# Splitting the softmax-denominator reciprocal in the attention stage into four column quarters spread over later slots of the Vector engine's schedule

A Trainium2 kernel in raw Bass, reviewed for correctness before it was run.

## The reference

~~~python
import numpy as np
import jax
import jax.numpy as jnp
def _softmax(x, axis=-1):
    return jax.nn.softmax(x, axis=axis)
def _gelu(x):
    return jax.nn.gelu(x, approximate=True)
def _silu(x):
    return jax.nn.silu(x)
def _sigmoid(x):
    return jax.nn.sigmoid(x)
def _layernorm(x, axis=-1, eps=1e-05):
    m = jnp.mean(x, axis=axis, keepdims=True)
    v = jnp.var(x, axis=axis, keepdims=True)
    return (x - m) / jnp.sqrt(v + eps)
def _scatter_add(tgt, idx, src, axis=0):
    return tgt.at[idx].add(src)
def _segment_sum(src, seg, n):
    return jax.ops.segment_sum(src, seg, n)
kernel_name = 'mk_seq_preln_d1_jaxref_r4_e8a406'
def setup_inputs(seed: int=0):
    np.random.seed(seed)
    _w = jnp.asarray
    def _L0_attn_setup():
        import jax, jax.numpy as jnp
        import numpy as np
        EPS = 1e-10
        def scores_dtype(x):
            return x.dtype
        key = jax.random.key(seed)
        ks = jax.random.split(key, 5)
        B, S, D, N, H = (2, 512, 256, 16, 64)
        init_range = 0.02
        residual = jax.random.normal(ks[0], (B, S, D), dtype=jnp.float32)
        W_key = jax.random.normal(ks[1], (N, D, H), dtype=jnp.float32) * init_range
        W_query = jax.random.normal(ks[2], (N, D, H), dtype=jnp.float32) * init_range
        W_values = jax.random.normal(ks[3], (N, D, H), dtype=jnp.float32) * init_range
        W_output = jax.random.normal(ks[4], (N, H, D), dtype=jnp.float32) * init_range
        return {'residual': residual, 'W_key': W_key, 'W_query': W_query, 'W_values': W_values, 'W_output': W_output, 'Bias_key': jnp.zeros((N, H), jnp.float32), 'Bias_query': jnp.zeros((N, H), jnp.float32), 'Bias_values': jnp.zeros((N, H), jnp.float32), 'Bias_output': jnp.zeros((D,), jnp.float32)}
    _L0_attn_in = _L0_attn_setup()
    def _L0_ffn_setup():
        import jax, jax.numpy as jnp
        import numpy as np
        GROUP = 16
        EPS = 1e-05
        def _dequant(q, scale):
            w = q.astype(jnp.float32) / 7.5 - 1.0
            return w * jnp.repeat(scale, GROUP, axis=1)
        def _qlora_linear(x, q, scale, bias, la, lb):
            w = _dequant(q, scale)
            base = jnp.einsum('btd,od->bto', x, w) + bias
            lora = jnp.einsum('btr,or->bto', jnp.einsum('btd,rd->btr', x, la), lb)
            return base + lora
        def _layernorm(x, g, b):
            mu = jnp.mean(x, axis=-1, keepdims=True)
            var = jnp.mean(jnp.square(x - mu), axis=-1, keepdims=True)
            return (x - mu) * jax.lax.rsqrt(var + EPS) * g + b
        key = jax.random.key(seed)
        ks = jax.random.split(key, 6)
        D, R, B, T = (256, 32, 8, 1024)
        x = jax.random.normal(ks[0], (B, T, D), dtype=jnp.float32)
        qweights = jax.random.randint(ks[1], (6, D, D), 0, 16, dtype=jnp.int32)
        scales = jax.random.uniform(ks[2], (6, D, D // GROUP), dtype=jnp.float32)
        biases = jax.random.normal(ks[3], (6, D), dtype=jnp.float32) * 0.02
        lora_a = jax.random.normal(ks[4], (6, R, D), dtype=jnp.float32) * 0.02
        lora_b = jax.random.normal(ks[5], (6, D, R), dtype=jnp.float32) * 0.02
        ln_gamma = jnp.ones((3, D), dtype=jnp.float32)
        ln_beta = jnp.zeros((3, D), dtype=jnp.float32)
        return {'x': x, 'qweights': qweights, 'scales': scales, 'biases': biases, 'lora_a': lora_a, 'lora_b': lora_b, 'ln_gamma': ln_gamma, 'ln_beta': ln_beta}
    _L0_ffn_in = _L0_ffn_setup()
    _d = {'L0_attn_residual': _L0_attn_in['residual'], 'L0_attn_W_key': _L0_attn_in['W_key'], 'L0_attn_W_query': _L0_attn_in['W_query'], 'L0_attn_W_values': _L0_attn_in['W_values'], 'L0_attn_W_output': _L0_attn_in['W_output'], 'L0_attn_Bias_key': _L0_attn_in['Bias_key'], 'L0_attn_Bias_query': _L0_attn_in['Bias_query'], 'L0_attn_Bias_values': _L0_attn_in['Bias_values'], 'L0_attn_Bias_output': _L0_attn_in['Bias_output'], 'L0_ffn_qweights': _L0_ffn_in['qweights'], 'L0_ffn_scales': _L0_ffn_in['scales'], 'L0_ffn_biases': _L0_ffn_in['biases'], 'L0_ffn_lora_a': _L0_ffn_in['lora_a'], 'L0_ffn_lora_b': _L0_ffn_in['lora_b'], 'L0_ffn_ln_gamma': _L0_ffn_in['ln_gamma'], 'L0_ffn_ln_beta': _L0_ffn_in['ln_beta']}
    _x0 = _d['L0_attn_residual']
    _d['L0_attn_residual'] = jax.random.normal(jax.random.fold_in(jax.random.key(seed), 1), (2, 2048, 256), dtype=_x0.dtype)
    del _x0
    return _d
def reference(L0_attn_residual, L0_attn_W_key, L0_attn_W_query, L0_attn_W_values, L0_attn_W_output, L0_attn_Bias_key, L0_attn_Bias_query, L0_attn_Bias_values, L0_attn_Bias_output, L0_ffn_qweights, L0_ffn_scales, L0_ffn_biases, L0_ffn_lora_a, L0_ffn_lora_b, L0_ffn_ln_gamma, L0_ffn_ln_beta):
    def _L0_attn_ref(residual, W_key, W_query, W_values, W_output, Bias_key, Bias_query, Bias_values, Bias_output):
        import jax, jax.numpy as jnp
        import numpy as np
        EPS = 1e-10
        def scores_dtype(x):
            return x.dtype
        B, S, D = residual.shape
        N, _, H = W_key.shape
        keys = jnp.einsum('bse,neh->bsnh', residual, W_key) + Bias_key
        queries = jnp.einsum('bse,neh->bsnh', residual, W_query) + Bias_query
        values = jnp.einsum('bse,neh->bsnh', residual, W_values) + Bias_values
        scores = jnp.einsum('bknh,bqnh->bnqk', keys, queries) / jnp.sqrt(jnp.asarray(H, scores_dtype(residual)))
        q_idx = jnp.arange(S)[:, None]
        k_idx = jnp.arange(S)[None, :]
        causal_mask = q_idx < k_idx
        scores = jnp.where(causal_mask[None, None, :, :], jnp.asarray(EPS, scores.dtype), scores)
        probs = jax.nn.softmax(scores, axis=3)
        weighted = jnp.einsum('bnqk,bknh->bqnh', probs, values)
        out = jnp.einsum('bqnh,nhe->bqe', weighted, W_output) + Bias_output
        return out
    def _L0_ffn_ref(x, qweights, scales, biases, lora_a, lora_b, ln_gamma, ln_beta):
        import jax, jax.numpy as jnp
        import numpy as np
        GROUP = 16
        EPS = 1e-05
        def _dequant(q, scale):
            w = q.astype(jnp.float32) / 7.5 - 1.0
            return w * jnp.repeat(scale, GROUP, axis=1)
        def _qlora_linear(x, q, scale, bias, la, lb):
            w = _dequant(q, scale)
            base = jnp.einsum('btd,od->bto', x, w) + bias
            lora = jnp.einsum('btr,or->bto', jnp.einsum('btd,rd->btr', x, la), lb)
            return base + lora
        def _layernorm(x, g, b):
            mu = jnp.mean(x, axis=-1, keepdims=True)
            var = jnp.mean(jnp.square(x - mu), axis=-1, keepdims=True)
            return (x - mu) * jax.lax.rsqrt(var + EPS) * g + b
        h = x
        for blk in range(3):
            i0, i1 = (2 * blk, 2 * blk + 1)
            y = _qlora_linear(h, qweights[i0], scales[i0], biases[i0], lora_a[i0], lora_b[i0])
            y = _layernorm(y, ln_gamma[blk], ln_beta[blk])
            y = jax.nn.gelu(y, approximate=False)
            y = _qlora_linear(y, qweights[i1], scales[i1], biases[i1], lora_a[i1], lora_b[i1])
            h = y + h
        return h
    x = L0_attn_residual
    x = x + _L0_attn_ref(_layernorm(x, axis=-1), L0_attn_W_key, L0_attn_W_query, L0_attn_W_values, L0_attn_W_output, L0_attn_Bias_key, L0_attn_Bias_query, L0_attn_Bias_values, L0_attn_Bias_output)
    x = x + _L0_ffn_ref(_layernorm(x, axis=-1), L0_ffn_qweights, L0_ffn_scales, L0_ffn_biases, L0_ffn_lora_a, L0_ffn_lora_b, L0_ffn_ln_gamma, L0_ffn_ln_beta)
    return x
_drawn_inputs = setup_inputs
def setup_inputs(seed=0):
    import zlib
    import numpy as np
    out = dict(_drawn_inputs(seed))
    spreads = {'L0_attn_Bias_key': (0.0, 2.0),
     'L0_attn_Bias_query': (0.0, 0.8),
     'L0_attn_Bias_values': (0.0, 0.1),
     'L0_attn_Bias_output': (0.0, 0.1),
     'L0_ffn_ln_gamma': (1.0, 0.2),
     'L0_ffn_ln_beta': (0.0, 0.1)}
    factors = {'L0_attn_W_key': 8.0,
     'L0_attn_W_query': 8.0,
     'L0_attn_W_values': 8.0,
     'L0_ffn_biases': 7.861,
     'L0_ffn_lora_a': 4.789,
     'L0_ffn_lora_b': 4.694}
    for name, (base, spread) in spreads.items():
        noise = np.random.default_rng([zlib.crc32(name.encode()), seed]).standard_normal(out[name].shape)
        drawn = base * np.exp(spread * noise) if base else spread * noise
        out[name] = jnp.asarray(drawn.astype(out[name].dtype))
    for name, factor in factors.items():
        out[name] = (out[name] * factor).astype(out[name].dtype)
    return out
~~~

## The kernel before

This version passed the check below.

Parts that the change does not touch are left out, as marked.

~~~python
from contextlib import ExitStack
import numpy as np
import concourse.bass as bass
from concourse import mybir
F32 = mybir.dt.float32
F32R = mybir.dt.float32r
BF16 = mybir.dt.bfloat16
I32 = mybir.dt.int32
ALU = mybir.AluOpType
ACT = mybir.ActivationFunctionType
AX = mybir.AxisListType
P = 128
CH = 512
SCORE_SCALE = 0.125
MASKED_RAW = 8e-10
MASKED = 1e-10
NEVER = -1e30
LN_EPS = 1e-5
START = 1
def start_counts(nc, sems):
    with nc.Block() as block:
        @block.sync
# ... lines 23 to 25 left out
def layernorm_and_weights(nc, x, qweights, scales, lora_a, lora_b, xnt, wt):
    n_layers, _, D = qweights.shape
    R = lora_a.shape[1]
# ... lines 29 to 31 left out
    with ExitStack() as ctx:
        def sb(name, shape, dt=F32):
            return ctx.enter_context(nc.sbuf_tensor(name, shape, dt))
        sems = []
        def sem(name):
            sems.append(ctx.enter_context(nc.semaphore(name)))
# ... lines 38 to 56 left out
        ps_w = ctx.enter_context(nc.psum_tensor("a_ps_w", [P, 2, halves * D], F32))
        ps_b = ctx.enter_context(nc.psum_tensor("a_ps_b", [P, CH], F32))
        ps_x = ctx.enter_context(nc.psum_tensor("a_ps_x", [P, 2, halves, CH], F32))
# ... lines 60 to 79 left out
        with nc.Block() as block:
# ... lines 81 to 143 left out
            def _(pe):
# ... lines 145 to 155 left out
                for l in range(n_layers):
                    if l >= 2:
                        pe.wait_ge(wt_ready, START + l - 1)
                    for s in range(halves):
                        for h in range(halves):
                            at = s * D + h * P
                            pe.matmul(ps_w[:, l % 2, at:at + P], w_deq[:, l, h, s * P:(s + 1) * P], ident[:, :],
                                      start=(s == 0 and h == 0), stop=False, skip_group_check=True)
                    if l + 1 < n_layers:
                        turn_lora_b(l + 1)
                    pe.wait_ge(lbt_ready, START + l + 1)
                    for s in range(halves):
                        mm = pe.matmul(ps_w[:, l % 2, s * D:(s + 1) * D], la_in[:, l, s * P:(s + 1) * P],
                                       lbt[:, l % 2], start=False, stop=True, skip_group_check=True)
                    mm.then_inc(w_summed, 1)
                with pe.Fori(0, n_chunks // 2) as i:
                    for b in range(2):
                        pe.wait_ge(xn_done, START + 2 * i + b + 1)
                        pe.wait_ge(xt_ready, START + 2 * i)
                        for s in range(halves):
                            for t in range(4):
                                mm = pe.transpose(ps_x[:, b, s, t * P:(t + 1) * P],
                                                  xn[:, b, t, s * P:(s + 1) * P], ident[:, :])
                        mm.then_inc(x_turned, 1)
            @block.scalar
            def _(act):
                def take_lora_b(l):
                    act.wait_ge(lb_turned, START + l + 1)
                    if l >= 2:
                        act.wait_ge(w_summed, START + l - 1)
                    nc.scalar.copy(lbt[:, l % 2], ps_b[0:R, 0:D]).then_inc(lbt_ready, 1)
                take_lora_b(0)
                for l in range(n_layers):
                    if l + 1 < n_layers:
                        take_lora_b(l + 1)
                    act.wait_ge(w_summed, START + l + 1)
                    nc.scalar.copy(w_t[:, l], ps_w[:, l % 2]).then_inc(wt_ready, 1)
                with act.Fori(0, n_chunks // 2) as i:
                    for b in range(2):
                        act.wait_ge(x_turned, START + 2 * i + b + 1)
                        act.wait_ge(xt_stored[b], START + 16 * i)
                        nc.scalar.copy(xt[:, b], ps_x[:, b]).then_inc(xt_ready, 1)
def tiles_of(group):
    order = [1, 2, 3, 0] if group == 3 else list(range(group + 1))
    out = []
    for chunk in order:
        for half in range(2):
            tile, at = [], 0
            for r in (2 * half, 2 * half + 1):
                q0 = 128 * r if chunk == group else 0
                w = CH - q0
                if at and at + w > CH:
                    at = CH
                tile.append((4 * chunk + r, q0, w, at))
                at += w
            out.append(tile)
    return out
GROUPS = [3, 2, 1, 0]
TILES = [(g, tile) for g in GROUPS for tile in tiles_of(g)]
NT = len(TILES)
FIRST_TILE = {g: min(t for t in range(NT) if TILES[t][0] == g) for g in GROUPS}
LAST_TILE = {g: max(t for t in range(NT) if TILES[t][0] == g) for g in GROUPS}
SLOTS = 6 * NT
NP_SLOTS = 3
def pool_ops_before(t):
    n = 0
    for k in range(min(t, LAST_TILE[1] + 1)):
        n += 2 if k == FIRST_TILE[TILES[k][0]] else 4
    return n
POOL_OPS = pool_ops_before(NT)
def slot_user_before(t):
    if t >= NP_SLOTS:
        return 0, t - NP_SLOTS
    return 1, max(k for k in range(NT) if k % NP_SLOTS == t % NP_SLOTS)
MAX_UNITS = [(h, qb, u, min(CH, 128 * (qb + 1) - CH * u))
             for c in GROUPS for qb in range(4 * c + 3, 4 * c - 1, -1) for u in range(c + 1) for h in range(2)]
NMAX = len(MAX_UNITS)
NPROJ = 12
PROJ_SLOT = [3 * u for u in range(NPROJ)]
MAX_SLOT = 37
LAST_MAX = {c: max(v for v in range(NMAX) if MAX_UNITS[v][1] // 4 == c) for c in GROUPS}
FIN = [("bc", 3, 30), ("vt", 3, 50), ("den", 3, 62), ("bc", 2, 66), ("mt", 3, 72), ("vt", 2, 86),
       ("mt", 2, 96), ("den", 2, 98), ("bc", 1, 101), ("vt", 1, 110), ("mt", 1, 112), ("den", 1, 116),
       ("bc", 0, 118), ("mt", 0, 119), ("den", 0, SLOTS), ("vt", 0, SLOTS)]
NFIN = len(FIN)
FIN_FIRST = [("mt", 3), ("mt", 2), ("mt", 1), ("mt", 0), ("vt", 3), ("vt", 2), ("vt", 1), ("vt", 0)]
NFIRST = len(FIN_FIRST)
def attention(nc, xnt, w_qkv, b_qkv, ot):
    n_chunks, _, halves, _ = xnt.shape
    n_b = n_chunks // 4
    n_pairs = w_qkv[0].shape[0] // 2
    N = n_b * n_pairs
    S = 4 * CH
    with ExitStack() as ctx:
        def sb(name, shape, dt=F32):
            return ctx.enter_context(nc.sbuf_tensor(name, shape, dt))
        sems = []
        def sem(name):
            sems.append(ctx.enter_context(nc.semaphore(name)))
            return sems[-1]
        ident = sb("ident", [P, P])
        ident_bf = sb("ident_bf", [P, P], BF16)
        never_above = sb("never_above", [P, P], BF16)
        mask_q = sb("mask_q", [P, CH])
        ones64 = sb("ones64", [P, 64])
        ones_row = sb("ones_row", [P, CH], BF16)
        select = sb("select", [P, 2, P], F32R)
        keys_after = sb("keys_after", [P, CH])
        masked_bias = sb("masked_bias", [P, 1])
        w_in = sb("w_in", [P, halves, 3, P])
        bias = sb("bias", [P, 3])
        xs = sb("xs", [P, 2, halves, CH])
        hi = [sb(f"hi_{m}", [P, S], F32R) for m in "qk"]
# ... lines 269 to 289 left out
        num = sb("num", [P, CH])
        den = sb("den", [P, CH])
        o_out = sb("o_out", [P, 2, CH])
        ps_s = ctx.enter_context(nc.psum_tensor("ps_s", [P, 2, 2 * CH], F32))
        ps_bg = ctx.enter_context(nc.psum_tensor("ps_bg", [P, 2, CH], F32))
        ps_o = ctx.enter_context(nc.psum_tensor("ps_o", [P, CH], F32))
        ps_fin = ctx.enter_context(nc.psum_tensor("ps_fin", [P, CH], F32))
# ... lines 297 to 299 left out
        consts = sem("consts")
        counted = sem("counted")
        w_loaded = sem("w_loaded")
        xs_loaded = [sem(f"xs_loaded{b}") for b in range(2)]
# ... lines 304 to 312 left out
        fin_written = sem("fin_written")
        fin_read = sem("fin_read")
        s_ready = sem("s_ready")
        p_ready = sem("p_ready")
# ... lines 317 to 325 left out
        def cols(c):
            return slice(CH * c, CH * (c + 1))
        def fin_before(i, k):
            return NFIN * i + NFIRST + k
        def fin_index(kind, c):
            return [e[:2] for e in FIN].index((kind, c))
        start_counts(nc, sems)
        with nc.Block() as block:
            @block.sync
            def _(sp):
# ... lines 336 to 349 left out
                def install(j, c):
                    sp.wait_ge(proj_read, START + NPROJ * (j + 1))
                    for h in range(2):
                        own = slice(64 * h, 64 * h + 64)
                        for dst, rows, src in ((qq[h], slice(0, 64), hi[0]), (qq[h], slice(64, 128), lo[0]),
                                               (qm[h], slice(0, 64), hi[0]), (kk[h], slice(0, 64), hi[1]),
                                               (kk[h], slice(64, 128), hi[1]), (kl[h], slice(0, 64), lo[1])):
                            sp.dma_start(dst[rows, cols(c)].bitcast(F32), src[own, cols(c)].bitcast(F32)
                                         ).then_inc(stack_in[c], 16)
                def install_max(c, written):
                    sp.wait_ge(fin_read, START + written)
                    for h in range(2):
                        for r in range(4):
                            at = CH * c + P * r
                            sp.dma_start(qm[h][64:65, at:at + P].bitcast(F32),
                                         m_row[4 * h + r:4 * h + r + 1, c, :].bitcast(F32)).then_inc(row_in[c], 16)
                load_weights(0)
# ... lines 367 to 372 left out
                for c in range(2):
                    load_x(1, c)
                for k, (kind, c) in enumerate(FIN_FIRST):
                    if kind == "mt":
                        install_max(c, k + 1)
                with sp.Fori(0, N) as i:
# ... lines 379 to 383 left out
                    for c in GROUPS:
                        sp.wait_ge(pv_done, START + NT * i + LAST_TILE[c] + 1)
                        install(i + 1, c)
                        install_max(c, fin_before(i, fin_index("mt", c)) + 1)
                        sp.wait_ge(o_ready, START + 4 * i + (3 - c) + 1)
                        sp.dma_start(ot[i // n_pairs, i % n_pairs, 3 - c], o_out[:, c % 2]).then_inc(o_stored[c % 2], 16)
# ... lines 390 to 397 left out
            def _(pool):
# ... lines 399 to 408 left out
                g.affine_select(out=tri, in_=tri, compare_op=ALU.is_ge, fill=NEVER,
                                base=0, pattern=[[-1, P]], channel_multiplier=1).then_inc(shaped, 1)
                pool.wait_ge(counted, START + 1)
                for h in range(2):
                    col = partial[:, h, 15, 4:5]
                    g.affine_select(out=col, in_=col, compare_op=ALU.not_equal, fill=NEVER,
                                    base=-(P - 1), pattern=[[0, 1]], channel_multiplier=1).then_inc(shaped, 1)
                with pool.Fori(0, N) as i:
                    n = 0
                    for t in range(LAST_TILE[1] + 1):
                        group, tile = TILES[t]
                        pool.wait_ge(p_ready, START + 2 * NT * i + 2 * t + 2)
                        if t == FIRST_TILE[group]:
                            if group == 1:
                                pool.wait_ge(fin_written, START + fin_before(i, fin_index("den", 3)) + 1)
                            else:
                                pool.wait_ge(fin_written, START + fin_before(i, 0))
                            for h in range(2):
                                pr = probs[h][:, t % NP_SLOTS]
                                g.tensor_tensor(acc[h][:, group % 2, :], pr[:, 0:CH], pr[:, CH:2 * CH], ALU.add).then_inc(added, 1)
                            n += 2
                            continue
                        for kb, q0, w, at in tile:
                            for h in range(2):
                                pool.wait_ge(added, START + POOL_OPS * i + n - 1)
                                g.tensor_tensor(acc[h][:, group % 2, q0:q0 + w], acc[h][:, group % 2, q0:q0 + w],
                                                probs[h][:, t % NP_SLOTS, at:at + w], ALU.add).then_inc(added, 1)
                                n += 1
            @block.tensor
            def _(pe):
# ... lines 439 to 461 left out
                def turn_max(j, c, before):
                    pe.wait_ge(max_ready, START + 4 * j + (3 - c) + 1)
                    pe.wait_ge(fin_read, START + before)
                    pe.matmul(ps_fin[0:8, 0:P], neg_max[:, c, :], ident[:, :],
                              start=True, stop=True).then_inc(fin_written, 1)
                def turn_values(c, before):
                    pe.wait_ge(fin_read, START + before)
                    for r in range(4):
                        mm = pe.transpose(ps_fin[:, r * P:(r + 1) * P], vt[:, CH * c + r * P:CH * c + (r + 1) * P],
                                          ident[:, :])
                    mm.then_inc(fin_written, 1)
                def spread_max(group, before):
                    pe.wait_ge(fin_read, START + before)
                    for h in range(2):
                        mm = pe.matmul(ps_fin[:, :], select[:, h, :], qm[h][:, cols(group)],
                                       start=(h == 0), stop=(h == 1))
                    mm.then_inc(fin_written, 1)
                def denominators(i, group, before):
                    pe.wait_ge(fin_read, START + before)
                    if group:
                        pe.wait_ge(added, START + POOL_OPS * i + pool_ops_before(LAST_TILE[group] + 1))
# ... lines 483 to 485 left out
                    else:
                        for t in range(FIRST_TILE[0], NT):
                            for kb, q0, w, at in TILES[t][1]:
                                for h in range(2):
                                    mm = pe.matmul(ps_fin[64 * h:64 * h + 64, q0:q0 + w], ones64[:, :],
                                                   probs[h][:, t % NP_SLOTS, at:at + w],
                                                   start=(kb == 0), stop=(kb == 3), skip_group_check=True)
                    mm.then_inc(fin_written, 1)
                def scores_wait(i, t, h):
                    group, tile = TILES[t]
                    if h == 0 and t == FIRST_TILE[group]:
                        pe.wait_ge(row_in[group], START + 128 * (i + 1))
                    if h == 0 and t == 0:
                        for c in (3, 2, 1):
                            pe.wait_ge(stack_in[c], START + 192 * (i + 1))
                    if h == 0 and t == LAST_TILE[3] - 1:
                        pe.wait_ge(stack_in[0], START + 192 * (i + 1))
                def scores(t, h, n):
                    group, tile = TILES[t]
                    kb, q0, w, at = tile[n]
                    q = slice(CH * group + q0, CH * (group + 1))
                    diagonal = kb // 4 == group
                    out = ps_s[:, h, at:at + w]
                    pe.matmul(out, kk[h][:, kb * P:(kb + 1) * P], qq[h][:, q], start=True, stop=False,
                              skip_group_check=True)
                    mm = pe.matmul(out, kl[h][:, kb * P:(kb + 1) * P], qm[h][:, q], start=False,
                                   stop=not diagonal, skip_group_check=True)
                    if diagonal:
                        mm = pe.matmul(ps_s[:, h, at:at + P], ident_bf[:, :], never_above[:, :], start=False,
                                       stop=True, skip_group_check=True)
                    if n == 1:
                        mm.then_inc(s_ready, 1)
                def weighted(i, t, n):
                    group, tile = TILES[t]
                    kb, q0, w, at = tile[n]
                    if n == 0:
                        pe.wait_ge(p_ready, START + 2 * NT * i + 2 * t + 2)
                        if t == FIRST_TILE[group]:
                            pe.wait_ge(num_ready, START + 4 * i + (3 - group))
                    first = t == FIRST_TILE[group] and n == 0
                    last = t == LAST_TILE[group] and n == 1
                    for h in range(2):
                        mm = pe.matmul(ps_o[64 * h:64 * h + 64, q0:q0 + w], v[:, kb, 64 * h:64 * h + 64],
                                       probs[h][:, t % NP_SLOTS, at:at + w], start=first, stop=last,
                                       skip_group_check=True)
                    if n == 1:
                        mm.then_inc(pv_done, 1)
                def between(i, n):
# ... lines 534 to 536 left out
                    if MAX_SLOT <= n < MAX_SLOT + NMAX:
                        max_unit(i + 1, n - MAX_SLOT)
                    for k, (kind, c, at) in enumerate(FIN):
                        if at != n:
                            continue
                        before = fin_before(i, k)
                        if kind == "bc":
                            spread_max(c, before)
                        elif kind == "vt":
                            turn_values(c, before)
                        elif kind == "den":
                            denominators(i, c, before)
                        else:
# ... lines 550 to 553 left out
                for n in range(NMAX):
                    max_unit(0, n)
                for k, (kind, c) in enumerate(FIN_FIRST):
                    if kind == "mt":
                        turn_max(0, c, k)
                    else:
# ... lines 560 to 564 left out
                with pe.Fori(0, N) as i:
                    for t in range(NT):
# ... lines 567 to 573 left out
                        for n in range(2):
                            weighted(i, t, n)
                            between(i, 6 * t + 4 + n)
                    between(i, SLOTS)
            @block.scalar
            def _(act):
                def high(j, u):
# ... lines 581 to 585 left out
                    nc.scalar.activation(hi[m][:, cols(c)], ps_bg[:, u % 2, :], ACT.Identity,
                                         bias=bias[:, m:m + 1]).then_inc(hi_ready, 1)
                def evacuate(j, kind, c, written):
                    act.wait_ge(fin_written, START + written)
                    if kind == "vt":
                        nc.scalar.copy(v[:, 4 * c:4 * c + 4, :].rearrange("p b h -> p (b h)"), ps_fin[:, :]
                                       ).then_inc(fin_read, 1)
                    elif kind == "mt":
                        act.wait_ge(row_in[c], START + 128 * j)
                        nc.scalar.copy(m_row[:, c, :], ps_fin[0:8, 0:P]).then_inc(fin_read, 1)
                def masked_weight(i, group, written):
                    act.wait_ge(fin_written, START + written)
                    act.wait_ge(step, START + 3 * (4 * i + 3 - group))
                    nc.scalar.activation(e0[:, :], ps_fin[:, :], ACT.Exp, bias=masked_bias[:, 0:1],
                                         scale=SCORE_SCALE).then_inc(fin_read, 1)
                act.wait_ge(w_loaded, START + 144)
                for u in range(NPROJ):
                    high(0, u)
                act.wait_ge(consts, START + 1)
                for k, (kind, c) in enumerate(FIN_FIRST):
                    evacuate(0, kind, c, k + 1)
                with act.Fori(0, N) as i:
                    for t in range(NT):
                        group, tile = TILES[t]
                        width = tile[1][3] + tile[1][2]
                        for h in range(2):
                            act.wait_ge(s_ready, START + 2 * NT * i + 2 * t + h + 1)
                            if h == 0:
                                ago, k = slot_user_before(t)
                                if ago == 0:
                                    act.wait_ge(pv_done, START + NT * i + k + 1)
                                if ago == 0 and k <= LAST_TILE[1]:
                                    act.wait_ge(added, START + POOL_OPS * i + pool_ops_before(k + 1))
                                if ago == 1:
                                    act.wait_ge(fin_written, START + fin_before(i, 0))
                                    act.wait_ge(added, START + POOL_OPS * i)
                            nc.scalar.activation(probs[h][:, t % NP_SLOTS, 0:width], ps_s[:, h, 0:width], ACT.Exp,
                                                 scale=SCORE_SCALE).then_inc(p_ready, 1)
                        for n in range(6 * t, 6 * t + 6 + (t == NT - 1)):
                            for u in range(NPROJ):
                                if PROJ_SLOT[u] == n:
                                    high(i + 1, u)
                            for k, (kind, c, at) in enumerate(FIN):
                                if at == n:
                                    if kind == "bc":
                                        masked_weight(i, c, fin_before(i, k) + 1)
                                    elif kind != "den":
                                        evacuate(i + 1, kind, c, fin_before(i, k) + 1)
            @block.vector
            def _(dve):
# ... lines 636 to 642 left out
                        return
                    dve.wait_ge(hi_ready, START + 8 * j + 2 * c + m + 1)
                    e.scalar_tensor_tensor(lo[m][:, cols(c)], ps_bg[:, u % 2, :], bias[:, m:m + 1],
                                           hi[m][:, cols(c)].bitcast(F32), ALU.add, ALU.subtract
                                           ).then_inc(proj_read, 1)
                    if m == 0:
                        for h in range(2):
                            own = slice(64 * h, 64 * h + 64)
                            e.tensor_copy(q_pad[h][own, cols(c)], hi[0][own, cols(c)].bitcast(F32))
                    else:
                        e.tensor_copy(k_bf[:, cols(c)], hi[1][:, cols(c)].bitcast(F32)).then_inc(bf_ready, 1)
                def take_max(j, n):
                    h, qb, u, w = MAX_UNITS[n]
                    dve.wait_ge(max_scores, START + NMAX * j + n + 1)
                    if u == qb // 4:
                        e.memset(wait_here[:, n % 4:n % 4 + 1], 0.0)
                    to = partial[:, h, qb, u:u + 1]
                    if u == qb // 4:
                        e.tensor_tensor_reduce(junk[:, n % 2, 0:w], ps_bg[:, n % 2, 0:w], mask_q[:, CH - w:CH], 1.0,
                                               3 * NEVER, ALU.add, ALU.max, to).then_inc(max_read, 1)
                    else:
                        e.reduce_max(to, ps_bg[:, n % 2, 0:w], AX.X).then_inc(max_read, 1)
                    c = qb // 4
                    if n == LAST_MAX[c]:
                        dve.wait_ge(max_read, START + NMAX * j + n + 1)
                        e.tensor_reduce(neg_max[:, c, :].rearrange("p (h r) -> p h r", h=2),
                                        partial[:, :, 4 * c:4 * c + 4, :], AX.X, ALU.max,
                                        negate=True).then_inc(max_ready, 1)
                def scan(j, c):
                    e.tensor_tensor_scan(out=v_sum[:, cols(c)], data0=ones_row[:, :], data1=vt[:, cols(c)],
                                         initial=0.0, op0=ALU.mult, op1=ALU.add).then_inc(sums_ready, 1)
                    dve.wait_ge(sums_ready, START + 4 * j + (3 - c) + 1)
                    if c < 3:
                        dve.wait_ge(tail_ready, START + 4 * j + (3 - c))
                    e.tensor_tensor(v_tail[:, c:c + 1], v_tail[:, c + 1:c + 2], v_sum[:, CH * c + CH - 1:CH * c + CH],
                                    ALU.add).then_inc(tail_ready, 1)
                def masked_part(i, group, read):
                    dve.wait_ge(fin_read, START + read)
                    base = 3 * (4 * i + 3 - group)
                    dve.wait_ge(tail_ready, START + 4 * (i + 1))
                    e.tensor_scalar(e0[:, :], e0[:, :], 1.0, None, ALU.min).then_inc(step, 1)
                    dve.wait_ge(step, START + base + 1)
                    e.scalar_tensor_tensor(masked_num[:, :], v_sum[:, cols(group)], v_tail[:, group:group + 1],
                                           e0[:, :], ALU.subtract, ALU.mult).then_inc(step, 1)
                    e.scalar_tensor_tensor(masked_den[:, :], keys_after[:, :], float(CH * (3 - group)),
                                           e0[:, :], ALU.add, ALU.mult).then_inc(step, 1)
                def take_numerator(i, group):
                    dve.wait_ge(pv_done, START + NT * i + LAST_TILE[group] + 1)
                    dve.wait_ge(step, START + 3 * (4 * i + 3 - group) + 2)
                    e.tensor_tensor(num[:, :], ps_o[:, :], masked_num[:, :], ALU.subtract).then_inc(num_ready, 1)
                def normalise(i, group, written):
                    n = 4 * i + 3 - group
                    dve.wait_ge(fin_written, START + written)
                    dve.wait_ge(step, START + 3 * n + 3)
                    e.tensor_tensor(den[:, :], ps_fin[:, :], masked_den[:, :], ALU.add).then_inc(fin_read, 1)
                    dve.wait_ge(fin_read, START + written)
                    e.reciprocal(den[:, :], den[:, :]).then_inc(counted, 1)
                    dve.wait_ge(counted, START + 1 + n + 1)
                    dve.wait_ge(num_ready, START + n + 1)
                    dve.wait_ge(o_stored[group % 2], START + 16 * (2 * i + (3 - group) // 2))
                    e.tensor_tensor(o_out[:, group % 2, :], num[:, :], den[:, :], ALU.mult).then_inc(o_ready, 1)
                e.memset(partial[:, :, :, 0:4], 3 * NEVER)
                e.memset(partial[:, :, :, 4:5], MASKED_RAW)
                e.memset(ones_row[:, :], 1.0).then_inc(counted, 1)
                for h in range(2):
                    e.memset(q_pad[h][:, :], 0.0)
                    e.memset(qm[h][64:128, :].bitcast(F32), 0.0)
                    e.memset(kl[h][64:128, :].bitcast(F32), 0.0)
                    e.memset(select[:, h, :].bitcast(F32), 0.0)
                e.memset(ones64[:, :], 1.0)
                e.memset(v_tail[:, :], 0.0)
                e.memset(masked_bias[:, :], MASKED)
                e.memset(neg_max[:, :, :], 0.0).then_inc(set_up, 1)
                dve.wait_ge(set_up, START + 1)
                for h in range(2):
                    e.memset(kl[h][64:65, :].bitcast(F32), 1.0)
                    e.memset(select[64:65, h, 64 * h:64 * h + 64].bitcast(F32), 1.0)
                dve.wait_ge(counted, START + 1)
                e.tensor_tensor_scan(out=num[:, :], data0=ones_row[:, :], data1=ones_row[:, :], initial=0.0,
                                     op0=ALU.mult, op1=ALU.add).then_inc(set_up, 1)
                dve.wait_ge(set_up, START + 2)
                dve.wait_ge(shaped, START + 6)
                e.tensor_scalar(keys_after[:, :], num[:, :], -1.0, float(CH), ALU.mult, ALU.add).then_inc(consts, 1)
                dve.wait_ge(consts, START + 1)
                dve.wait_ge(w_loaded, START + 144)
                for u in range(NPROJ):
                    low(0, u)
                for n in range(NMAX):
                    take_max(0, n)
                for c in GROUPS:
                    scan(0, c)
                with dve.Fori(0, N) as i:
                    for n in range(SLOTS + 1):
                        for g in (3, 2, 1):
                            if n == 6 * (LAST_TILE[g] + 1):
                                take_numerator(i, g)
                        for u in range(NPROJ):
                            if PROJ_SLOT[u] == n:
                                low(i + 1, u)
                        if MAX_SLOT <= n < MAX_SLOT + NMAX:
                            take_max(i + 1, n - MAX_SLOT)
                        for k, (kind, c, at) in enumerate(FIN):
                            if at == n:
                                if kind == "bc":
                                    masked_part(i, c, fin_before(i, k) + 1)
                                elif kind == "den":
                                    if c == 0:
                                        take_numerator(i, 0)
                                    normalise(i, c, fin_before(i, k) + 1)
                                elif kind == "vt":
                                    scan(i + 1, c)
def feed_forward(nc, x, ot, wt, w_out, b_out, biases, gamma, beta, out):
    n_chunks = x.shape[0]
    D = w_out.shape[1]
    halves = D // P
    n_pairs = w_out.shape[0] // P
    n_blk = gamma.shape[0]
    with ExitStack() as ctx:
        def sb(name, shape, dt=F32):
            return ctx.enter_context(nc.sbuf_tensor(name, shape, dt))
        sems = []
        def sem(name):
            sems.append(ctx.enter_context(nc.semaphore(name)))
            return sems[-1]
        ident = sb("c_ident", [P, P])
        minus_half = sb("c_minus_half", [P, 4])
        wo = sb("c_wo", [P, n_pairs, D])
        w = sb("c_w", [P, 2 * n_blk, halves, D])
        b_out_row = sb("c_b_out_row", [P, D])
        b1_row = sb("c_b1_row", [P, n_blk, D])
        b2 = sb("c_b2", [P, n_blk, halves])
        ga = sb("c_ga", [P, n_blk, halves])
        be = sb("c_be", [P, n_blk, halves])
        o_in = [sb(f"c_o_in{L}", [P, n_pairs, CH]) for L in range(2)]
        x_in = [sb(f"c_x_in{L}", [P, 4, D]) for L in range(2)]
        xb = [sb(f"c_xb{L}", [P, 4, D]) for L in range(2)]
        x1 = [sb(f"c_x1{L}", [P, 4, D]) for L in range(2)]
        y = [sb(f"c_y{L}", [P, 4, D]) for L in range(2)]
        z = [sb(f"c_z{L}", [P, 4, D]) for L in range(2)]
        ht = [sb(f"c_ht{L}", [P, halves, CH]) for L in range(2)]
        yt = [sb(f"c_yt{L}", [P, halves, CH]) for L in range(2)]
        fin = [sb(f"c_fin{L}", [P, 4, D]) for L in range(2)]
        stats = [sb(f"c_stats{L}", [P, 4, 6]) for L in range(2)]
        mv = [sb(f"c_mv{L}", [P, 4, 2]) for L in range(2)]
        var_eps = [sb(f"c_var{L}", [P, 4]) for L in range(2)]
        rstd = [sb(f"c_rstd{L}", [P, 4]) for L in range(2)]
        ps_y = [ctx.enter_context(nc.psum_tensor(f"c_ps_y{L}", [P, 4, D], F32)) for L in range(2)]
        ps_t = [ctx.enter_context(nc.psum_tensor(f"c_ps_t{L}", [P, halves, CH], F32)) for L in range(2)]
        wait_here = sb("c_wait_here", [P, 1])
        zeroed = sem("c_zeroed")
        ident_ready = sem("c_ident_ready")
        w_loaded = sem("c_w_loaded")
        o_loaded = [sem(f"c_o_loaded{L}") for L in range(2)]
        x_loaded = [sem(f"c_x_loaded{L}") for L in range(2)]
        xb_ready = [sem(f"c_xb_ready{L}") for L in range(2)]
        y_summed = [sem(f"c_y_summed{L}") for L in range(2)]
        y_taken = [sem(f"c_y_taken{L}") for L in range(2)]
        stats_done = [sem(f"c_stats_done{L}") for L in range(2)]
        mv_done = [sem(f"c_mv_done{L}") for L in range(2)]
# ... lines 802 to 809 left out
        YS = 2 + n_blk
        ZS = 1 + n_blk
# ... lines 812 to 823 left out
        with nc.Block() as block:
# ... lines 825 to 868 left out
            def _(pe):
# ... lines 870 to 879 left out
                with pe.Fori(0, n_chunks // 2) as i:
                    for L in range(2):
                        pe.wait_ge(o_loaded[L], START + 16 * i + 16)
                        pe.wait_ge(y_taken[L], START + YS * i)
                        for t in range(4):
                            for a in range(n_pairs):
                                mm = pe.matmul(ps_y[L][:, t, :], o_in[L][:, a, t * P:(t + 1) * P], wo[:, a, :],
                                               start=(a == 0 and t % 2 == 0), stop=(a == n_pairs - 1),
                                               skip_group_check=True)
                        mm.then_inc(y_summed[L], 1)
                    for L in range(2):
                        turn_z(i, 0, L)
                    for k in range(n_blk):
                        for L in range(2):
# ... lines 894 to 898 left out
                            for t in range(4):
                                for s in range(halves):
                                    mm = pe.matmul(ps_y[L][:, t, :], ht[L][:, s, t * P:(t + 1) * P], w[:, 2 * k, s, :],
                                                   start=(s == 0 and t % 2 == 0), stop=(s == halves - 1),
                                                   skip_group_check=True)
                            mm.then_inc(y_summed[L], 1)
# ... lines 905 to 987 left out
def program(nc, residual, w_key, w_query, w_values, w_output, b_key, b_query, b_values, b_output,
            qweights, scales, biases, lora_a, lora_b, ln_gamma, ln_beta, out):
    B, S, D = residual.shape
# ... lines 991 to 994 left out
    xnt = nc.dram_tensor("xn_turned", [n_chunks, P, halves, CH], F32).ap()
    wt = nc.dram_tensor("weights_turned", [qweights.shape[0], P, halves, D], F32).ap()
    ot = nc.dram_tensor("heads_turned", [B, n_pairs, 4, P, CH], F32).ap()
# ... lines 998 to 1002 left out
_INS = ["L0_attn_residual", "L0_attn_W_key", "L0_attn_W_query", "L0_attn_W_values", "L0_attn_W_output",
# ... lines 1004 to 1006 left out
def kernel(**inputs):
# ... lines 1008 to 1011 left out
    for name in _INS:
        a = np.ascontiguousarray(inputs[name])
        arrays[f"in_{name}"] = a
        args.append(nc.dram_tensor(f"in_{name}", a.shape, mybir.dt.from_np(a.dtype), kind="ExternalInput").ap())
    shape = arrays["in_L0_attn_residual"].shape
    args.append(nc.dram_tensor("out_0", shape, F32, kind="ExternalOutput").ap())
# ... lines 1018 to 1021 left out
~~~

## The change

In the attention stage, the Vector engine used to add the denominator, invert all 512 columns and scale the output in a single slot, which held up its other per-slot work. The change separates this into `denominator`, which frees `ps_fin` at the original slot, four `invert` calls on 128 columns each at the next four slots (`GAP = 1`), and `normalise`, which runs after the last quarter. Slots past the end of the pair's schedule are clamped to `SLOTS`, so group 0 still finishes within the iteration. The `counted` semaphore now advances by four per group and its wait is scaled to match.

~~~diff
--- before.py
+++ after.py
@@ -214,8 +214,9 @@
 TILES = [(g, tile) for g in GROUPS for tile in tiles_of(g)]
 NT = len(TILES)
 FIRST_TILE = {g: min(t for t in range(NT) if TILES[t][0] == g) for g in GROUPS}
 LAST_TILE = {g: max(t for t in range(NT) if TILES[t][0] == g) for g in GROUPS}
+GAP = 1
 SLOTS = 6 * NT
 NP_SLOTS = 3
 def pool_ops_before(t):
     n = 0
@@ -689,16 +690,21 @@
                 def take_numerator(i, group):
                     dve.wait_ge(pv_done, START + NT * i + LAST_TILE[group] + 1)
                     dve.wait_ge(step, START + 3 * (4 * i + 3 - group) + 2)
                     e.tensor_tensor(num[:, :], ps_o[:, :], masked_num[:, :], ALU.subtract).then_inc(num_ready, 1)
-                def normalise(i, group, written):
+                def denominator(i, group, written):
                     n = 4 * i + 3 - group
                     dve.wait_ge(fin_written, START + written)
                     dve.wait_ge(step, START + 3 * n + 3)
                     e.tensor_tensor(den[:, :], ps_fin[:, :], masked_den[:, :], ALU.add).then_inc(fin_read, 1)
-                    dve.wait_ge(fin_read, START + written)
-                    e.reciprocal(den[:, :], den[:, :]).then_inc(counted, 1)
-                    dve.wait_ge(counted, START + 1 + n + 1)
+                def invert(i, group, quarter, written):
+                    if quarter == 0:
+                        dve.wait_ge(fin_read, START + written)
+                    part = den[:, P * quarter:P * (quarter + 1)]
+                    e.reciprocal(part, part).then_inc(counted, 1)
+                def normalise(i, group):
+                    n = 4 * i + 3 - group
+                    dve.wait_ge(counted, START + 1 + 4 * (n + 1))
                     dve.wait_ge(num_ready, START + n + 1)
                     dve.wait_ge(o_stored[group % 2], START + 16 * (2 * i + (3 - group) // 2))
                     e.tensor_tensor(o_out[:, group % 2, :], num[:, :], den[:, :], ALU.mult).then_inc(o_ready, 1)
                 e.memset(partial[:, :, :, 0:4], 3 * NEVER)
@@ -741,15 +747,21 @@
                                 low(i + 1, u)
                         if MAX_SLOT <= n < MAX_SLOT + NMAX:
                             take_max(i + 1, n - MAX_SLOT)
                         for k, (kind, c, at) in enumerate(FIN):
+                            for quarter in range(4):
+                                if kind == "den" and n == min(at + GAP * (quarter + 1), SLOTS):
+                                    if quarter == 0 and at == n:
+                                        take_numerator(i, 0)
+                                        denominator(i, 0, fin_before(i, k) + 1)
+                                    invert(i, c, quarter, fin_before(i, k) + 1)
+                                    if quarter == 3:
+                                        normalise(i, c)
                             if at == n:
                                 if kind == "bc":
                                     masked_part(i, c, fin_before(i, k) + 1)
-                                elif kind == "den":
-                                    if c == 0:
-                                        take_numerator(i, 0)
-                                    normalise(i, c, fin_before(i, k) + 1)
+                                elif kind == "den" and at < SLOTS:
+                                    denominator(i, c, fin_before(i, k) + 1)
                                 elif kind == "vt":
                                     scan(i + 1, c)
 def feed_forward(nc, x, ot, wt, w_out, b_out, biases, gamma, beta, out):
     n_chunks = x.shape[0]
~~~

## The check

The check is the build for the chip, then a run in the instruction-level simulator with its race detector on. The run must end, and the outputs must be finite and agree with the reference within bounds. The ways it can end:

A. it passes
B. a data race: two accesses to the same memory (SBUF, PSUM or DRAM) that nothing orders, a PSUM bank conflict among them
C. a semaphore race: a wait that different increments can meet, or an increment or clear that is not ordered with a wait and can change what the wait sees
D. deadlock or hang: instructions wait on each other for ever, whether the build finds the cycle, the simulator stops, or the run times out
E. NaN or inf turns up in an output or on the way
F. wrong values: finite, but they differ from the reference by more than the check allows
G. a read of memory that was never written or still holds another tile's data, or an access out of bounds
H. the build refuses the kernel: no space, an operand or instruction that the hardware rules do not allow, or a check of the builder such as low-precision accumulation
I. the chip stops the program with an error

## The review, before the run

**Schedule.** The groups have 8, 6, 4 and 2 tiles, so NT = 20 and SLOTS = 120. The `den` entries sit at 62, 98, 116 and 120. The quarters therefore land at 63–66, 99–102, 117–120, and all four at 120 for group 0. Every quarter is emitted once. `take_numerator(i, 0)` is emitted only for the entry with `at == n`, which is group 0. The `at < SLOTS` test keeps its `denominator` from running twice.

**`counted`.** The setup memset gives START+1, then each group adds four. The wait `START + 1 + 4 * (n + 1)` with `n = 4*i + 3 - group` equals the total after that group's fourth quarter. The groups run 3, 2, 1, 0, so n rises by one each time. The visible outside waits ask only for START+1 during setup. All visible increments come from the Vector engine in order.

**`fin_read`.** `denominator` still increments it at the original slot, so the `ps_fin` hand-off does not move. `invert` quarter 0 waits for that same count one slot later. ScalarE may have raised it further by then. The next increment needs TensorE to have seen `fin_read` at this value first, so no other increment can stand in for it. Quarters 1–3 come after that wait in the same stream, so the read-after-write on `den` is covered.

**`den` reuse.**
- Group 3 finishes at 66, before the write at 98.
- Group 2 finishes at 102, before the write at 116.
- Group 1 finishes at 120 in k = 11, and group 0's write comes in k = 14, later in the same FIN walk.

**`num` reuse.** It is rewritten at 84, 108 and 120. Its readers are now at 66, 102 and 120, with group 1's reader first at 120. No value is overwritten early in program order.

**`masked_num` and `masked_den`.** `denominator` stays at its slot, so `masked_den` is read before the next `masked_part`. `normalise(1)` now waits on `num_ready` after `masked_part(0)`. The earlier ordering of `masked_num` survives. TensorE waits on `num_ready` at group 0's first tile before `spread_max` at 118, and that reaches the Vector engine through `fin_written` and `fin_read`.

**Deadlock.** Stores for groups 3, 2 and 1 move four slots later.
- The next pair's tile 0 needs `stack_in[1]`, which the sync engine reaches after `o_ready` of group 2 at slot 102.
- `stack_in[0]` is needed by ScalarE at slot 0 and by TensorE at tile 6 of the next pair, and depends on `o_ready` of group 1 at slot 120 of this pair.
- Slots 117–120 need this pair's TensorE and ScalarE work.
- `normalise(1)` needs group 3's store and `normalise(0)` needs group 2's store, and both come earlier.

No cycle appears.

**Numerics.** Reciprocal is elementwise, and the four slices `P*quarter` to `P*(quarter+1)` cover 512 columns exactly.

**Least trusted place.** This is slot 120, between `normalise(1)` and `take_numerator(i, 0)` with `denominator(i, 0)`. The multiply reads `num` and `den`, and the next instructions overwrite them. Earlier, `masked_part(0)` stood between them with a self-wait on `step`, which ordered the reads. Now the waits on `pv_done`, `step` and `fin_written` cover only events that do not follow the multiply.

What remains is a write-after-read inside one engine. The Trainium skill's PSUM page says the queue is strict FIFO, and its VectorE page says the next operation does not start until the pipe empties, though one that is not held starts earlier. Its measured hazard is read-after-write, not this one. The write-after-write pairs here are still waited on: `counted` for `den`, `num_ready` for `num`. The values are therefore right, and the exposure is a detector that demands a semaphore even for this direction. The double-buffered `junk` and the four-column `wait_here` show that the code is careful about reuse on one engine, so the risk is real.

Chances: A 0.65, B 0.24, C 0.03, D 0.03, E 0.01, F 0.02, G 0.01, H 0.01, I 0.00.

Forecast: A

## The result

The version failed with a data race.

~~~text
RaceCondition: Single-core race (core 0)
WRITE(num) without proper synchronization with prior op READ(num) which is DVE instruction #526, but this WRITE is only synchronized with DVE instructions through #525.
Prior Instruction I-3806 : DVE TensorTensor wait:S[o_stored1]>=R[DVE_tmp_3803] out=[dt.float32@o_out_set+512:[[1024, 128], [1, 512]]] in=[dt.float32@num_set:[[512, 128], [1, 512]], dt.float32@den_set:[[512, 128], [1, 512]]] op=AluOpType.mult  update:S[o_ready]++1
Current Instruction I-3813 : DVE TensorTensor wait:S[step]>=R[DVE_tmp_3810] out=[dt.float32@num_set:[[512, 128], [1, 512]]] in=[dt.float32@ps_o_set:[[512, 128], [1, 512]], dt.float32@masked_num_set:[[512, 128], [1, 512]]] op=AluOpType.subtract  update:S[num_ready]++1
~~~

## The repair

A later version passed the same check. Against the failing version:

~~~diff
--- before.py
+++ after.py
@@ -684,18 +684,19 @@
                     e.tensor_scalar(e0[:, :], e0[:, :], 1.0, None, ALU.min).then_inc(step, 1)
                     dve.wait_ge(step, START + base + 1)
                     e.scalar_tensor_tensor(masked_num[:, :], v_sum[:, cols(group)], v_tail[:, group:group + 1],
                                            e0[:, :], ALU.subtract, ALU.mult).then_inc(step, 1)
                     e.scalar_tensor_tensor(masked_den[:, :], keys_after[:, :], float(CH * (3 - group)),
                                            e0[:, :], ALU.add, ALU.mult).then_inc(step, 1)
                 def take_numerator(i, group):
                     dve.wait_ge(pv_done, START + NT * i + LAST_TILE[group] + 1)
                     dve.wait_ge(step, START + 3 * (4 * i + 3 - group) + 2)
+                    dve.wait_ge(o_ready, START + 4 * i + 3 - group)
                     e.tensor_tensor(num[:, :], ps_o[:, :], masked_num[:, :], ALU.subtract).then_inc(num_ready, 1)
                 def denominator(i, group, written):
                     n = 4 * i + 3 - group
                     dve.wait_ge(fin_written, START + written)
                     dve.wait_ge(step, START + 3 * n + 3)
                     e.tensor_tensor(den[:, :], ps_fin[:, :], masked_den[:, :], ALU.add).then_inc(fin_read, 1)
                 def invert(i, group, quarter, written):
                     if quarter == 0:
                         dve.wait_ge(fin_read, START + written)
~~~

## Why

The fault is the reuse of `num` at slot 120. `normalise(i, 1)` reads `num`, and `take_numerator(i, 0)` overwrites it on the same engine with no wait that follows the read.

The message fits only this pair. The earlier read writes `o_out+512` and waits on `o_stored1`, so its group is odd, 3 or 1. Group 3's multiply falls at slot 66, and the next write of `num`, for group 2, comes at slot 84 with `masked_part(2)` between them. Group 1's multiply falls at slot 120, and `take_numerator(i, 0)` is the next Vector instruction.

Entry ("den", 1, 116) with `GAP = 1` puts its quarters at 117, 118, 119 and 120. Entry ("bc", 0, 118) puts `masked_part(i, 0)` at 118, after quarter 1 of the same slot because of the order of `FIN`. The Vector engine's order is therefore:

- 118: quarter 1, then the minimum on `e0`, `masked_num`, `masked_den`;
- 119: quarter 2;
- 120: quarter 3, the multiply of `normalise(i, 1)`, then the subtract of `take_numerator(i, 0)`.

The multiply is #526 in the message, and quarter 3 is the engine instruction just before it, which fits #525. The line `dve.wait_ge(counted, START + 1 + 4 * (n + 1))` waits for quarter 3, which is why the engine is known to be finished "through #525".

The subtract adds two waits. `dve.wait_ge(step, START + 3 * (4 * i + 3 - group) + 2)` is met by `masked_num` at slot 118, three instructions before quarter 3. `pv_done` comes from TensorE's last weighted matmul, which does not depend on the multiply. The multiply's only increment goes to `o_ready`, and no printed line of the Vector engine waits on that.

Before the change, the multiply of group 1 sat at slot 116. `masked_part(i, 0)` at 118 came after it, so the `step` waits were met only by Vector instructions later than the multiply. They ordered the reuse of `num` without being written for it. Spreading the inversion moved the reader past those instructions, and the waits then proved too little.

The repair adds `dve.wait_ge(o_ready, START + 4 * i + 3 - group)` to `take_numerator`. Each `normalise` raises `o_ready` once, in group order 3, 2, 1, 0. For group 0 the wait is START + 4i + 3, which is exactly the increment of group 1's multiply. The awaited instruction stands earlier in the same stream, so no cycle arises. This is a real ordering and not a silenced check.

The same line covers `den`. `denominator(i, 0)` overwrites `den` after `take_numerator(i, 0)`, while the same multiply reads `den`. Its own waits, `fin_written` and `step`, do not follow the multiply. That this pair would have been reported next is an inference, not run.

For groups 3, 2 and 1 the added wait names an older multiply. The failing run reported neither group 3 to group 2 nor group 2 to group 1 before group 1 to group 0; group 0 to group 3 of the next iteration lies after it. For group 0 to group 3 of the next iteration and group 3 to group 2, the self-waits in `masked_part` already order the reuse. For group 2 to group 1, slots 102 to 108, `masked_part(1)` comes at 101, before the multiply. Any ordering there goes through the exchange of `max_scores` and `max_read` with TensorE, and the lines of `max_unit` are left out. The evidence does not settle whether the wait is needed there.

## On a chip

Nothing shown demonstrates harm on a chip, and the checker may be the only one to object. The Trainium skill's PSUM and VectorE pages describe a strict FIFO queue and a pipeline flush between operations, and the same-engine hazard that the VectorE page measured is a read of data just written, not an overwrite of data just read. The VectorE page also says that an instruction that is not held starts earlier, so the flush alone does not settle this pair, and its safety is not measured.

## The review in hindsight

The review found the exact place and the cause but chose A. It wrote that the multiply "reads `num` and `den`, and the next instructions overwrite them" and that the remaining waits "cover only events that do not follow the multiply". That is the tool's finding.

The statement "What remains is a write-after-read inside one engine" was right, and the review named the risk of "a detector that demands a semaphore even for this direction". The step that went wrong is the weighing: it gave a data race 0.24 and let the engine's in-order behaviour count for more than the missing wait. The check as stated asks whether anything orders two accesses to the same memory, and the review had just shown that no wait does. The earlier code gave the matching hint: each multiply that read `num` was followed by a Vector instruction whose completion the next writer waited for, and the review itself said that `masked_part(0)` used to play this part.

The counts of `counted`, `fin_read` and the slots were right. So was the remark that `masked_num` stays ordered: the run reached slot 120 without a report on it.

## What to carry to other kernels

When work is moved later in one engine's schedule, list the next overwrite of every buffer it reads, and check that some wait before that overwrite is met only after the moved reader has finished, or that an explicit drain stands between the two on that engine. A wait that ordered the reuse by accident, through an instruction that used to stand between, can stop doing so when the order changes. Here the race detector rejected a write after a read on one engine because no wait covered the read, although the instructions are in program order. The repair here waits on the increment that the reader already makes; in another kernel, check that the awaited count cannot be reached before that increment.
